# Earlier computation of the third layer's half-precision scale inside the second layer's aggregation, with the adjacency turning split around it

A Trainium2 kernel in raw Bass, reviewed for correctness before it was run.

## The reference

~~~python
import numpy as np
import jax
import jax.numpy as jnp
def _softmax(x, axis=-1):
    return jax.nn.softmax(x, axis=axis)
def _gelu(x):
    return jax.nn.gelu(x, approximate=True)
def _silu(x):
    return jax.nn.silu(x)
def _sigmoid(x):
    return jax.nn.sigmoid(x)
def _layernorm(x, axis=-1, eps=1e-05):
    m = jnp.mean(x, axis=axis, keepdims=True)
    v = jnp.var(x, axis=axis, keepdims=True)
    return (x - m) / jnp.sqrt(v + eps)
def _scatter_add(tgt, idx, src, axis=0):
    return tgt.at[idx].add(src)
def _segment_sum(src, seg, n):
    return jax.ops.segment_sum(src, seg, n)
kernel_name = 'mk_gnn_ffn_d2_gnn_r16_5e4a3f'
def setup_inputs(seed: int=0):
    np.random.seed(seed)
    _w = jnp.asarray
    def _rec_inputs():
        import jax
        import jax.numpy as jnp
        _gk = jax.random.key(seed)
        x = -0.0003713 + 1 * jax.random.normal(jax.random.fold_in(_gk, 1), (3125, 256), jnp.float32)
        _s = jax.random.randint(jax.random.fold_in(_gk, 2), (25000,), 0, 3125, jnp.int32)
        _d = jax.random.randint(jax.random.fold_in(_gk, 3), (25000,), 0, 3125, jnp.int32)
        _loop = jnp.arange(3125, dtype=jnp.int32)
        src = jnp.concatenate([_s, _d, _loop])
        dst = jnp.concatenate([_d, _s, _loop])
        _o = jnp.argsort(dst, stable=True)
        src = src[_o]
        dst = dst[_o]
        return (x, src, dst)
    x, src, dst = _rec_inputs()
    def _L0_gnn_setup():
        import jax, jax.numpy as jnp
        import numpy as np
        N = 3125
        E = 25000
        DIMS = [(256, 512), (512, 512), (512, 256)]
        EPS = 1e-05
        def _sage_bn_relu(h, src, dst, Wl, bl, Wr, gamma, beta):
            agg = jax.ops.segment_sum(h[src], dst, num_segments=N)
            deg = jax.ops.segment_sum(jnp.ones((src.shape[0],), h.dtype), dst, num_segments=N)
            mean_agg = agg / jnp.maximum(deg, 1.0)[:, None]
            out = mean_agg @ Wl + bl + h @ Wr
            mu = out.mean(axis=0)
            var = out.var(axis=0)
            out = (out - mu) * jax.lax.rsqrt(var + EPS) * gamma + beta
            return jax.nn.relu(out)
        key = jax.random.key(seed)
        ks = jax.random.split(key, 2 + 3 * len(DIMS))
        inp = {}
        inp['x'] = jax.random.normal(ks[0], (N, DIMS[0][0]), jnp.float32)
        inp['edge_index'] = jax.random.randint(ks[1], (2, E), 0, N, dtype=jnp.int64)
        for i, (di, do) in enumerate(DIMS):
            s = 1.0 / np.sqrt(di)
            k0, k1, k2 = jax.random.split(ks[2 + i], 3)
            inp[f'Wl{i}'] = jax.random.uniform(k0, (di, do), jnp.float32, -s, s)
            inp[f'bl{i}'] = jax.random.uniform(k1, (do,), jnp.float32, -s, s)
            inp[f'Wr{i}'] = jax.random.uniform(k2, (di, do), jnp.float32, -s, s)
            inp[f'gamma{i}'] = jnp.ones((do,), jnp.float32)
            inp[f'beta{i}'] = jnp.zeros((do,), jnp.float32)
        return inp
    _L0_gnn_all = _L0_gnn_setup()
    _L0_gnn_in = {k: v for k, v in _L0_gnn_all.items() if k in ('Wl0', 'bl0', 'Wr0', 'gamma0', 'beta0', 'Wl1', 'bl1', 'Wr1', 'gamma1', 'beta1', 'Wl2', 'bl2', 'Wr2', 'gamma2', 'beta2')}
    del _L0_gnn_all
    def _L0_ffn_setup():
        import jax, jax.numpy as jnp
        import numpy as np
        DIM = 256
        H = 8
        D = 64
        G = 64
        INNER = H * D
        SCALE = D ** (-0.5)
        key = jax.random.key(seed)
        ks = jax.random.split(key, 12)
        B, N = (4, 1024)
        x = jax.random.normal(ks[0], (B, N, DIM), dtype=jnp.float32)
        s = lambda fan_in: 1.0 / np.sqrt(fan_in)
        W_fx = jax.random.normal(ks[1], (DIM, INNER), dtype=jnp.float32) * s(DIM)
        b_fx = jnp.zeros((INNER,), dtype=jnp.float32)
        W_x = jax.random.normal(ks[2], (DIM, INNER), dtype=jnp.float32) * s(DIM)
        b_x = jnp.zeros((INNER,), dtype=jnp.float32)
        A = jax.random.normal(ks[3], (G, D), dtype=jnp.float32)
        Q, _ = jnp.linalg.qr(A.T)
        W_slice = Q[:, :G].astype(jnp.float32)
        b_slice = jnp.zeros((G,), dtype=jnp.float32)
        W_q = jax.random.normal(ks[4], (D, D), dtype=jnp.float32) * s(D)
        W_k = jax.random.normal(ks[5], (D, D), dtype=jnp.float32) * s(D)
        W_v = jax.random.normal(ks[6], (D, D), dtype=jnp.float32) * s(D)
        W_out = jax.random.normal(ks[7], (INNER, DIM), dtype=jnp.float32) * s(INNER)
        b_out = jnp.zeros((DIM,), dtype=jnp.float32)
        temperature = jnp.ones((1, H, 1, 1), dtype=jnp.float32) * 0.5
        return {'x': x, 'W_fx': W_fx, 'b_fx': b_fx, 'W_x': W_x, 'b_x': b_x, 'W_slice': W_slice, 'b_slice': b_slice, 'W_q': W_q, 'W_k': W_k, 'W_v': W_v, 'W_out': W_out, 'b_out': b_out, 'temperature': temperature}
    _L0_ffn_all = _L0_ffn_setup()
    _L0_ffn_in = {k: v for k, v in _L0_ffn_all.items() if k in ('W_fx', 'b_fx', 'W_x', 'b_x', 'W_slice', 'b_slice', 'W_q', 'W_k', 'W_v', 'W_out', 'b_out', 'temperature')}
    del _L0_ffn_all
    def _L1_gnn_setup():
        import jax, jax.numpy as jnp
        import numpy as np
        N_NODES = 6250
        F_DIM = 256
        NNZ = 100000
        def _prelu(x, a):
            return jnp.where(x >= 0, x, a * x)
        def _hconv(x, W, b, src, dst, n):
            xt = x @ W
            ones = jnp.ones(src.shape, xt.dtype)
            D = jax.ops.segment_sum(ones, src, num_segments=n)
            B = jax.ops.segment_sum(ones, dst, num_segments=n)
            Dinv = jnp.where(D > 0, 1.0 / D, 0.0)
            Binv = jnp.where(B > 0, 1.0 / B, 0.0)
            m = jax.ops.segment_sum(xt[src], dst, num_segments=n) * Binv[:, None]
            out = jax.ops.segment_sum(m[dst], src, num_segments=n) * Dinv[:, None]
            return out + b
        key = jax.random.key(seed)
        k0, k1, k2, k3 = jax.random.split(key, 4)
        x = jax.random.normal(k0, (N_NODES, F_DIM), dtype=jnp.float32)
        edge_index = jax.random.randint(k1, (2, NNZ), 0, N_NODES, dtype=jnp.int32)
        scale = (2.0 / F_DIM) ** 0.5
        W1 = jax.random.normal(k2, (F_DIM, F_DIM), dtype=jnp.float32) * scale
        W2 = jax.random.normal(k3, (F_DIM, F_DIM), dtype=jnp.float32) * scale
        b1 = jnp.zeros((F_DIM,), jnp.float32)
        b2 = jnp.zeros((F_DIM,), jnp.float32)
        a = jnp.full((1,), 0.25, jnp.float32)
        return {'x': x, 'edge_index': edge_index, 'W1': W1, 'b1': b1, 'W2': W2, 'b2': b2, 'a': a}
    _L1_gnn_all = _L1_gnn_setup()
    _L1_gnn_in = {k: v for k, v in _L1_gnn_all.items() if k in ('W1', 'b1', 'W2', 'b2', 'a')}
    del _L1_gnn_all
    def _L1_ffn_setup():
        import jax, jax.numpy as jnp
        import numpy as np
        TOP_K = 2
        LN_EPS = 1e-05
        key = jax.random.key(seed)
        ks = jax.random.split(key, 8)
        B, S, D, E, H = (16, 1024, 256, 8, 1024)
        x = jax.random.normal(ks[0], (B, S, D), dtype=jnp.float32)
        Wr = jax.random.normal(ks[1], (D, E), dtype=jnp.float32) * 0.1
        br = jnp.zeros((E,), dtype=jnp.float32)
        ln_g = jnp.ones((E, D), dtype=jnp.float32)
        ln_b = jnp.zeros((E, D), dtype=jnp.float32)
        W1 = jax.random.normal(ks[2], (E, D, H), dtype=jnp.float32) * (1.0 / np.sqrt(D))
        b1 = jnp.zeros((E, H), dtype=jnp.float32)
        W2 = jax.random.normal(ks[3], (E, H, D), dtype=jnp.float32) * (1.0 / np.sqrt(H))
        b2 = jnp.zeros((E, D), dtype=jnp.float32)
        return {'x': x, 'Wr': Wr, 'br': br, 'ln_g': ln_g, 'ln_b': ln_b, 'W1': W1, 'b1': b1, 'W2': W2, 'b2': b2}
    _L1_ffn_all = _L1_ffn_setup()
    _L1_ffn_in = {k: v for k, v in _L1_ffn_all.items() if k in ('Wr', 'br', 'ln_g', 'ln_b', 'W1', 'b1', 'W2', 'b2')}
    del _L1_ffn_all
    return {'x': x, 'src': src, 'dst': dst, 'L0_gnn_Wl0': _L0_gnn_in['Wl0'], 'L0_gnn_bl0': _L0_gnn_in['bl0'], 'L0_gnn_Wr0': _L0_gnn_in['Wr0'], 'L0_gnn_gamma0': _L0_gnn_in['gamma0'], 'L0_gnn_beta0': _L0_gnn_in['beta0'], 'L0_gnn_Wl1': _L0_gnn_in['Wl1'], 'L0_gnn_bl1': _L0_gnn_in['bl1'], 'L0_gnn_Wr1': _L0_gnn_in['Wr1'], 'L0_gnn_gamma1': _L0_gnn_in['gamma1'], 'L0_gnn_beta1': _L0_gnn_in['beta1'], 'L0_gnn_Wl2': _L0_gnn_in['Wl2'], 'L0_gnn_bl2': _L0_gnn_in['bl2'], 'L0_gnn_Wr2': _L0_gnn_in['Wr2'], 'L0_gnn_gamma2': _L0_gnn_in['gamma2'], 'L0_gnn_beta2': _L0_gnn_in['beta2'], 'L0_ffn_W_fx': _L0_ffn_in['W_fx'], 'L0_ffn_b_fx': _L0_ffn_in['b_fx'], 'L0_ffn_W_x': _L0_ffn_in['W_x'], 'L0_ffn_b_x': _L0_ffn_in['b_x'], 'L0_ffn_W_slice': _L0_ffn_in['W_slice'], 'L0_ffn_b_slice': _L0_ffn_in['b_slice'], 'L0_ffn_W_q': _L0_ffn_in['W_q'], 'L0_ffn_W_k': _L0_ffn_in['W_k'], 'L0_ffn_W_v': _L0_ffn_in['W_v'], 'L0_ffn_W_out': _L0_ffn_in['W_out'], 'L0_ffn_b_out': _L0_ffn_in['b_out'], 'L0_ffn_temperature': _L0_ffn_in['temperature'], 'L1_gnn_W1': _L1_gnn_in['W1'], 'L1_gnn_b1': _L1_gnn_in['b1'], 'L1_gnn_W2': _L1_gnn_in['W2'], 'L1_gnn_b2': _L1_gnn_in['b2'], 'L1_gnn_a': _L1_gnn_in['a'], 'L1_ffn_Wr': _L1_ffn_in['Wr'], 'L1_ffn_br': _L1_ffn_in['br'], 'L1_ffn_ln_g': _L1_ffn_in['ln_g'], 'L1_ffn_ln_b': _L1_ffn_in['ln_b'], 'L1_ffn_W1': _L1_ffn_in['W1'], 'L1_ffn_b1': _L1_ffn_in['b1'], 'L1_ffn_W2': _L1_ffn_in['W2'], 'L1_ffn_b2': _L1_ffn_in['b2']}
def reference(x, src, dst, L0_gnn_Wl0, L0_gnn_bl0, L0_gnn_Wr0, L0_gnn_gamma0, L0_gnn_beta0, L0_gnn_Wl1, L0_gnn_bl1, L0_gnn_Wr1, L0_gnn_gamma1, L0_gnn_beta1, L0_gnn_Wl2, L0_gnn_bl2, L0_gnn_Wr2, L0_gnn_gamma2, L0_gnn_beta2, L0_ffn_W_fx, L0_ffn_b_fx, L0_ffn_W_x, L0_ffn_b_x, L0_ffn_W_slice, L0_ffn_b_slice, L0_ffn_W_q, L0_ffn_W_k, L0_ffn_W_v, L0_ffn_W_out, L0_ffn_b_out, L0_ffn_temperature, L1_gnn_W1, L1_gnn_b1, L1_gnn_W2, L1_gnn_b2, L1_gnn_a, L1_ffn_Wr, L1_ffn_br, L1_ffn_ln_g, L1_ffn_ln_b, L1_ffn_W1, L1_ffn_b1, L1_ffn_W2, L1_ffn_b2):
    import jax
    import jax.numpy as jnp
    def _L0_gnn_ref(x, edge_index, Wl0, bl0, Wr0, gamma0, beta0, Wl1, bl1, Wr1, gamma1, beta1, Wl2, bl2, Wr2, gamma2, beta2):
        import jax, jax.numpy as jnp
        import numpy as np
        N = 3125
        E = 25000
        DIMS = [(256, 512), (512, 512), (512, 256)]
        EPS = 1e-05
        def _sage_bn_relu(h, src, dst, Wl, bl, Wr, gamma, beta):
            agg = jax.ops.segment_sum(h[src], dst, num_segments=N)
            deg = jax.ops.segment_sum(jnp.ones((src.shape[0],), h.dtype), dst, num_segments=N)
            mean_agg = agg / jnp.maximum(deg, 1.0)[:, None]
            out = mean_agg @ Wl + bl + h @ Wr
            mu = out.mean(axis=0)
            var = out.var(axis=0)
            out = (out - mu) * jax.lax.rsqrt(var + EPS) * gamma + beta
            return jax.nn.relu(out)
        src, dst = (edge_index[0], edge_index[1])
        params = [(Wl0, bl0, Wr0, gamma0, beta0), (Wl1, bl1, Wr1, gamma1, beta1), (Wl2, bl2, Wr2, gamma2, beta2)]
        h = x
        for Wl, bl, Wr, g, b in params:
            h = _sage_bn_relu(h, src, dst, Wl, bl, Wr, g, b)
        return h
    def _L0_ffn_ref(x, W_fx, b_fx, W_x, b_x, W_slice, b_slice, W_q, W_k, W_v, W_out, b_out, temperature):
        import jax, jax.numpy as jnp
        import numpy as np
        DIM = 256
        H = 8
        D = 64
        G = 64
        INNER = H * D
        SCALE = D ** (-0.5)
        B, N, _ = x.shape
        fx_mid = (x @ W_fx + b_fx).reshape(B, N, H, D).transpose(0, 2, 1, 3)
        x_mid = (x @ W_x + b_x).reshape(B, N, H, D).transpose(0, 2, 1, 3)
        temp = jnp.clip(temperature, 0.1, 5.0)
        slice_weights = jax.nn.softmax((x_mid @ W_slice + b_slice) / temp, axis=-1)
        slice_norm = slice_weights.sum(axis=2)
        slice_token = jnp.einsum('bhnc,bhng->bhgc', fx_mid, slice_weights)
        slice_token = slice_token / (slice_norm[..., None] + 1e-05)
        q = slice_token @ W_q
        k = slice_token @ W_k
        v = slice_token @ W_v
        attn = jax.nn.softmax(jnp.einsum('bhgc,bhkc->bhgk', q, k) * SCALE, axis=-1)
        out_slice = jnp.einsum('bhgk,bhkc->bhgc', attn, v)
        out_x = jnp.einsum('bhgc,bhng->bhnc', out_slice, slice_weights)
        out_x = out_x.transpose(0, 2, 1, 3).reshape(B, N, INNER)
        return out_x @ W_out + b_out
    def _L1_gnn_ref(x, edge_index, W1, b1, W2, b2, a):
        import jax, jax.numpy as jnp
        import numpy as np
        N_NODES = 6250
        F_DIM = 256
        NNZ = 100000
        def _prelu(x, a):
            return jnp.where(x >= 0, x, a * x)
        def _hconv(x, W, b, src, dst, n):
            xt = x @ W
            ones = jnp.ones(src.shape, xt.dtype)
            D = jax.ops.segment_sum(ones, src, num_segments=n)
            B = jax.ops.segment_sum(ones, dst, num_segments=n)
            Dinv = jnp.where(D > 0, 1.0 / D, 0.0)
            Binv = jnp.where(B > 0, 1.0 / B, 0.0)
            m = jax.ops.segment_sum(xt[src], dst, num_segments=n) * Binv[:, None]
            out = jax.ops.segment_sum(m[dst], src, num_segments=n) * Dinv[:, None]
            return out + b
        src, dst = (edge_index[0], edge_index[1])
        n = x.shape[0]
        h = _prelu(_hconv(x, W1, b1, src, dst, n), a)
        h = _hconv(h, W2, b2, src, dst, n) + x
        return _prelu(h, a)
    def _L1_ffn_ref(x, Wr, br, ln_g, ln_b, W1, b1, W2, b2):
        import jax, jax.numpy as jnp
        import numpy as np
        TOP_K = 2
        LN_EPS = 1e-05
        B, S, D = x.shape
        N = B * S
        xt = x.reshape(N, D)
        logits = xt @ Wr + br
        probs = jax.nn.softmax(logits, axis=-1)
        top_p, top_idx = jax.lax.top_k(probs, TOP_K)
        weights = top_p / top_p.sum(axis=-1, keepdims=True)
        mu = xt.mean(axis=-1, keepdims=True)
        var = ((xt - mu) ** 2).mean(axis=-1, keepdims=True)
        xn = (xt - mu) * jax.lax.rsqrt(var + LN_EPS)
        xe = xn[None, :, :] * ln_g[:, None, :] + ln_b[:, None, :]
        h = jax.nn.gelu(jnp.einsum('end,edh->enh', xe, W1) + b1[:, None, :], approximate=False)
        y = jnp.einsum('enh,ehd->end', h, W2) + b2[:, None, :]
        y_tok = jnp.transpose(y, (1, 0, 2))
        sel = jnp.take_along_axis(y_tok, top_idx[:, :, None], axis=1)
        out = (weights[:, :, None] * sel).sum(axis=1)
        return out.reshape(B, S, D)
    edge_index = jnp.stack([src, dst])
    x = x + _L0_gnn_ref(_layernorm(x, axis=-1), edge_index, L0_gnn_Wl0, L0_gnn_bl0, L0_gnn_Wr0, L0_gnn_gamma0, L0_gnn_beta0, L0_gnn_Wl1, L0_gnn_bl1, L0_gnn_Wr1, L0_gnn_gamma1, L0_gnn_beta1, L0_gnn_Wl2, L0_gnn_bl2, L0_gnn_Wr2, L0_gnn_gamma2, L0_gnn_beta2)
    x = x + _L0_ffn_ref(_layernorm(x, axis=-1)[None], L0_ffn_W_fx, L0_ffn_b_fx, L0_ffn_W_x, L0_ffn_b_x, L0_ffn_W_slice, L0_ffn_b_slice, L0_ffn_W_q, L0_ffn_W_k, L0_ffn_W_v, L0_ffn_W_out, L0_ffn_b_out, L0_ffn_temperature)[0]
    x = x + _L1_gnn_ref(_layernorm(x, axis=-1), edge_index, L1_gnn_W1, L1_gnn_b1, L1_gnn_W2, L1_gnn_b2, L1_gnn_a)
    x = x + _L1_ffn_ref(_layernorm(x, axis=-1)[None], L1_ffn_Wr, L1_ffn_br, L1_ffn_ln_g, L1_ffn_ln_b, L1_ffn_W1, L1_ffn_b1, L1_ffn_W2, L1_ffn_b2)[0]
    return x
_drawn_inputs = setup_inputs
def setup_inputs(seed=0):
    import zlib
    import numpy as np
    out = dict(_drawn_inputs(seed))
    spreads = {'L0_gnn_gamma0': (1.0, 0.2),
     'L0_gnn_beta0': (0.0, 0.1),
     'L0_gnn_gamma1': (1.0, 0.2),
     'L0_gnn_beta1': (0.0, 0.1),
     'L0_gnn_gamma2': (1.0, 0.2),
     'L0_gnn_beta2': (0.0, 0.1),
     'L0_ffn_b_fx': (0.0, 0.1),
     'L0_ffn_b_x': (0.0, 0.591),
     'L0_ffn_b_slice': (0.0, 0.8),
     'L0_ffn_b_out': (0.0, 0.1),
     'L0_ffn_temperature': (0.5, 0.6),
     'L1_gnn_b1': (0.0, 0.1),
     'L1_gnn_b2': (0.0, 0.1),
     'L1_ffn_br': (0.0, 0.1),
     'L1_ffn_ln_g': (1.0, 0.2),
     'L1_ffn_ln_b': (0.0, 0.297),
     'L1_ffn_b1': (0.0, 0.307),
     'L1_ffn_b2': (0.0, 0.1)}
    factors = {'L0_gnn_bl0': 8.0,
     'L0_gnn_bl1': 8.0,
     'L0_gnn_bl2': 8.0,
     'L0_ffn_W_x': 6.377,
     'L0_ffn_W_slice': 6.522,
     'L0_ffn_W_q': 8.0,
     'L0_ffn_W_k': 8.0}
    for name, (base, spread) in spreads.items():
        noise = np.random.default_rng([zlib.crc32(name.encode()), seed]).standard_normal(out[name].shape)
        drawn = base * np.exp(spread * noise) if base else spread * noise
        out[name] = jnp.asarray(drawn.astype(out[name].dtype))
    for name, factor in factors.items():
        out[name] = (out[name] * factor).astype(out[name].dtype)
    return out
~~~

## The kernel before

This version passed the check below.

Parts that the change does not touch are left out, as marked.

~~~python
import concourse.bass as bass
from concourse import mybir
from contextlib import ExitStack, contextmanager
P = 128
N = 3125
EDGES = 53125
F = 256
HID = 512
T = -(-N // P)
TAIL = N - (T - 1) * P
BT = 5
NB = T // BT
BC = BT * P
TURNS = 3
XT = -(-TURNS * BT * BC // (2 * 256))
HB = BC // 2
LAST = N - (NB - 1) * BC - HB
EC = -(-EDGES // P)
GQ = 8
GE = GQ * P
NG = EC // GQ
RW = 512
ER = EC * P // RW
RQ = RW // P
LOOK = 4
GROUP = GQ * 16
AROW = T * BC
ZW = 2000
ASIZE = NB * P * AROW
EPS = 1e-5
LN_SCALE = 1024.0
BN_BOUND = 56.0
SCOL = 340
HEADS, DH, G = 8, 64, 64
EXPERTS, EH = 8, 1024
CAP = 256
CHUNKS = (2 * N + EXPERTS * (CAP - 1)) // CAP
SLOTS = CHUNKS * CAP
CT = CAP // P
SC = SLOTS // P
TR = 4 * P
EK = EH // P
EV = EK + 4
fp32, fp16, i32, u32 = mybir.dt.float32, mybir.dt.float16, mybir.dt.int32, mybir.dt.uint32
ALU, ACT, AX = mybir.AluOpType, mybir.ActivationFunctionType, mybir.AxisListType
class Order:
    def __init__(self, eng, sem):
        self.eng, self.sem, self.base, self.n, self.turn, self.per = eng, sem, 0, 0, None, 0
    def mark(self, ins):
        ins.then_inc(self.sem, 1)
        self.n += 1
    def settle(self):
        if self.turn is None:
            self.eng.wait_ge(self.sem, self.base + self.n)
# ... lines 55 to 72 left out
def build(nc, x, src, dst, w, out):
    ctx = ExitStack()
    with ctx:
        def sb(name, shape, dt=fp32):
            return ctx.enter_context(nc.sbuf_tensor(name, shape, dt))
        def sem(name):
            return ctx.enter_context(nc.semaphore(name))
        def dram(name, shape, dt):
            return nc.dram_tensor(name, shape, dt, kind="Internal").ap()
# ... lines 82 to 132 left out
        ps = ctx.enter_context(nc.psum_tensor("ps", [P, 8, 512], fp32))
# ... lines 134 to 314 left out
        DIMS = [(2, 4), (4, 4), (4, 2)]
        PASSES = [1, 2, 1]
        FIRST = [0, NB, 3 * NB, 4 * NB]
# ... lines 318 to 411 left out
        def _(pool):
# ... lines 413 to 465 left out
            pool.wait_ge(ent[1][5], NB * 8 + 1)
            pool.dma_start(wr3, w["L0_gnn_Wr2"].rearrange("(d p) f -> p d f", p=P)).then_inc(w2_in, 16)
            pool.dma_start(wl3, w["L0_gnn_Wl2"].rearrange("(d p) f -> p d f", p=P)).then_inc(w2_in, 16)
            pool.wait_ge(chunk_used[NB - 1], FIRST[3] + 1)
            pool.wait_ge(agg[2][0], 2 * NB + 2)
# ... lines 471 to 527 left out
        def _(act):
# ... lines 529 to 532 left out
            for l in range(3):
                act.sem_inc(ent[l][1], 1)
                act.sem_inc(ent[l][4], 1)
                act.sem_inc(ent[l][6], 1 if l == 0 else 4)
            act.wait_ge(zero_ready, 1)
            for b in range(NB):
# ... lines 539 to 555 left out
            def products_done(b, fo):
                rps, rdone = ent[0][5:7]
                wait(rps, b * 4 + (fo + 2))
                k = 2 * (fo % 2)
                nc.scalar.activation(two(tfeat[:, fo, nodes(b)]), ps[:, k:k + 2, 0:HB],
                                     ACT.Identity, bias=vec[0][:, 0, fo:fo + 1]).then_inc(rdone, 1)
            def half_nodes(b, h):
                return bass.ds(b * BC + h * HB, HB)
            def half_relu(l, b, h):
                nfo = DIMS[l][1]
                if not isinstance(b, int) or b > 0:
                    wait(ent[l][5], (b - 1) * (2 * nfo) + ((h + 1) * nfo + 1))
                for f in range(4):
                    nc.scalar.activation(feat[:, f, h * HB:(h + 1) * HB], tfeat[:, f, half_nodes(b, h)], ACT.Relu,
                                         bias=bn_k[:, 3, f:f + 1], scale=bn_k[:, 0, f:f + 1]).then_inc(ent[l][0], 1)
            def half_done(l, b, h, c=HB):
                nfo = DIMS[l][1]
                rps, rdone = ent[l][5:7]
                for fo in range(nfo):
                    n = h * nfo + fo
                    wait(rps, b * (2 * nfo) + (n + 2))
                    nc.scalar.activation(tfeat[:, fo, bass.ds(b * BC + h * HB, c)], ps[:, 4 + n % 4, 0:c],
                                         ACT.Identity, bias=vec[l][:, 0, fo:fo + 1]).then_inc(rdone, 1)
            ln_sqrt(1)
# ... lines 580 to 584 left out
            with act.Fori(0, NB) as b:
# ... lines 586 to 589 left out
                wait(rps, b * 4 + 1)
                nc.scalar.activation(feat[:, 0:2, :], ps[:, 0:4, :].rearrange("p (f k) c -> p f (k c)", f=2)[:, :, 0:BC], ACT.Copy).then_inc(tcopied, 1)
                for fo in range(4):
                    products_done(b, fo)
# ... lines 594 to 602 left out
            def store_turned(n):
                sb_, db, s = n // NB, n % NB, n % TURNS
                wait(ad_turned[s], 16 * BT * (n // TURNS + 1))
                act.dma_start(ad[:, sb_, db * BT * BC:(db + 1) * BT * BC], turned[s].rearrange("p i c -> p (i c)")).then_inc(ad_out[s], 16)
            def turn_adjacency(first, end):
                for n in range(first, end):
                    sb_, db, s = n // NB, n % NB, n % TURNS
                    if n >= TURNS:
                        wait(ad_out[s], 16 * (n // TURNS))
                    for j in range(BT):
                        t = sb_ * BT + j
                        act.dma_start_transpose(turned[s][:, :, j * P:(j + 1) * P], at[:, db, t * BC:(t + 1) * BC]).then_inc(ad_turned[s], 16)
                    if n >= 1:
                        store_turned(n - 1)
                if end == NB * NB:
                    store_turned(end - 1)
            for l in (1, 2):
                rows, hi, lo, tps, tcopied, rps, rdone = ent[l]
                nfo = DIMS[l][1]
                hh, _ = halves(HID)
                wait(bn_done, l)
                wait(sc_ready, l)
                def high_rows(b, tiles):
                    for i in tiles:
                        wait(tps, b * BT + (i + 2))
                        t = bass.ds(b * BT + i, 1)
                        if l == 1:
                            nc.scalar.activation(hh[:, t, :], ps[:, i % 4:i % 4 + 1, :], ACT.Copy, scale=scale_of(1)[:, 0:1]).then_inc(hi, 1)
                        else:
                            nc.scalar.activation(halves(F)[0][:, t, :], ps[:, i % 4:i % 4 + 1, 0:F], ACT.Copy, scale=scale_of(2)[:, 0:1]).then_inc(hi, 1)
                def enter_block(b, last):
                    half_relu(l, b, 1)
                    high_rows(b, (0, 1))
                    half_done(l, b, 0)
                    high_rows(b, (2, 3))
                    if not last:
                        half_relu(l, b + 1, 0)
                    high_rows(b, (4,))
                    half_done(l, b, 1, LAST if last else HB)
                half_relu(l, 0, 0)
                enter_block(0, False)
                with act.Fori(1, NB - 1) as b:
                    enter_block(b, False)
                enter_block(NB - 1, True)
                if l == 1:
                    turn_adjacency(0, NB * NB)
                    wait(c_sum, 1)
                    nc.scalar.activation(w3norm, ps[:, 7, SCOL - 1:SCOL], ACT.Sqrt, scale=float(HID)).then_inc(c_norm, 1)
                bn_sqrt(2 + l, nfo)
            rows, lo, tps = ent[3]
            wait(bn_done, 3)
            with act.Fori(0, NB) as b:
                wait(tps, b * BT + 1)
                for f in range(2):
                    nc.scalar.activation(feat[:, f, :], tfeat[:, f, nodes(b)], ACT.Relu,
                                         bias=bn_k[:, 3, f:f + 1], scale=bn_k[:, 0, f:f + 1]).then_inc(rows, 1)
            act.sem_inc(f_tcp, 1)
            act.sem_inc(f_swc, 2)
            for s in (conv[2], r_tcp, e_gelu):
                act.sem_inc(s, 1)
            ln_sqrt(5)
            def transposed_copy(b, i, tps, tcp, bank, columns, base=0):
                wait(tps, b * BT + (base + BT + i + 1))
                nc.scalar.activation(columns, ps[:, bank, 0:F].rearrange("p (f c) -> p f c", f=2), ACT.Copy).then_inc(tcp, 1)
            def f_copy(t, i):
                wait(f_tps, t + 1)
                nc.scalar.activation(feat[:, 0:2, i * P:(i + 1) * P], ps[:, 7, 0:F].rearrange("p (f c) -> p f c", f=2), ACT.Copy).then_inc(f_tcp, 1)
            def f_exps(t, i):
                wait(f_sub, t + 2)
                nc.scalar.activation(logit[:, i % 3, :], logit[:, i % 3, :], ACT.Exp).then_inc(f_exp, 1)
            def f_weights(t, i):
                wait(f_used, t + (BT + 1))
                nc.scalar.activation(tfeat[:, :, bass.ds(t * P, P)], ps[:, 2 + i % 2, :].rearrange("p (k c) -> p k c", k=4), ACT.Copy).then_inc(f_swc, 1)
            three_stages(act.Fori(1, NB), f_copy, f_exps, f_weights)
            wait(f_dve, 7)
            nc.scalar.activation(att, att, ACT.Exp, scale=DH ** -0.5).then_inc(f_act, 1)
            wait(f_swc, T + 2)
            with act.Fori(0, NB) as b:
                for i in range(BT):
                    wait(f_rps, b * BT + (i + 1))
                    nc.scalar.activation(feat[:, :, i * P:(i + 1) * P], tfeat[:, :, bass.ds(b * BC + i * P, P)], ACT.Copy).then_inc(f_slot, 1)
            ln_sqrt(6)
            wait(c_sum, 2)
            nc.scalar.activation(wnorm, ps[:, 7, 200:202], ACT.Sqrt, scale=float(F)).then_inc(c_norm, 1)
            def conv_rows(k):
                _, tps, tcp, xps, hi, _ = conv
                def copy(t, i):
                    wait(tps, t + (k * T + BT + 1))
                    nc.scalar.activation(feat[:, 0:2, i * P:(i + 1) * P], ps[:, i % 2, 0:F].rearrange("p (f c) -> p f c", f=2), ACT.Copy).then_inc(tcp, 1)
                def high(t, i):
                    wait(xps, t + (k * T + 1))
# ... lines 694 to 706 left out
            with act.Fori(0, NB) as b:
# ... lines 708 to 711 left out
                for i in range(BT):
                    transposed_copy(b, i, r_tps, r_tcp, 5 + i % 2, feat[:, 0:2, i * P:(i + 1) * P])
                wait(e_xn, b * BT + BT)
                act.dma_start(xn_rows[bass.ds(b * BC, BC), :].rearrange("(t p) d -> p t d", p=P), xn[:, blk, :]).then_inc(xn_stored, 16)
# ... lines 716 to 725 left out
        def _(dve):
            o = Order(dve, dve_order)
            V = nc.vector
# ... lines 729 to 734 left out
            def step(ins):
                o.mark(ins)
                o.settle()
            dve.wait_ge(edges_in, 16 * 6)
            step(V.tensor_scalar(eint[:, 2, :], eint[:, 0, :], 7, None, ALU.arith_shift_right))
            o.mark(V.tensor_copy(eflt[:, 0:3, :], eint[:, 0:3, :]))
            o.settle()
            step(V.tensor_scalar(eflt[:, 3, :], eflt[:, 1, :], float(BC), None, ALU.is_ge))
            for k in range(2, NB):
# ... lines 744 to 766 left out
            for d in range(2):
                V.tensor_tensor(wxs[:, d, :].rearrange("p (h g) -> p h g", h=HEADS), ps[:, 5 + d, :].rearrange("p (h g) -> p h g", h=HEADS),
                                rtemp.unsqueeze(2).to_broadcast([P, HEADS, G]), ALU.mult).then_inc(fold_dve, 1)
            o.settle()
            o.mark(V.tensor_tensor(slice_bias[:, :].rearrange("p (h g) -> p h g", h=HEADS), bias_raw.rearrange("p (h g) -> p h g", h=HEADS),
                                   rtemp[0:1, :].unsqueeze(2).to_broadcast([1, HEADS, G]), ALU.mult))
# ... lines 773 to 794 left out
            def normalized(dst_ap, t, rows=xrows):
                return V.tensor_scalar(dst_ap, rows[:, bass.ds(t, 1), :].rearrange("p o c -> p (o c)"), ln_mv[:, bass.ds(t, 1), 0], ln_r[:, bass.ds(t, 1)],
                                       ALU.subtract, ALU.mult)
            def half_scale(k, cols):
                own = scale_of(k)
                V.tensor_reduce(own[:, 2:3], amax[:, 0:cols], AX.X, ALU.max).then_inc(sc_col, 1)
                dve.wait_ge(sc_row, k)
                step(V.tensor_reduce(sc1[:, 0:1], ps[0:1, 7, SCOL:SCOL + P], AX.X, ALU.max))
# ... lines 803 to 806 left out
                V.reciprocal(own[:, 0:1], own[:, 1:2]).then_inc(sc_ready, 1)
            def bn_bound(l):
                o.mark(V.scalar_tensor_tensor(out=amax[:, 0:4], in0=vec[l][:, 1, :], scalar=-1.0, in1=vec[l][:, 1, :], op0=ALU.mult, op1=ALU.max))
                o.mark(V.scalar_tensor_tensor(out=amax[:, 4:8], in0=vec[l][:, 2, :], scalar=-1.0, in1=vec[l][:, 2, :], op0=ALU.mult, op1=ALU.max))
                o.settle()
                step(V.scalar_tensor_tensor(out=amax[:, 0:4], in0=amax[:, 0:4], scalar=BN_BOUND, in1=amax[:, 4:8], op0=ALU.mult, op1=ALU.add))
            def block_releases():
                o.mark(V.tensor_copy(row_group, row_group_i))
                for b in range(NB):
                    o.mark(V.scalar_tensor_tensor(out=ejunk[0][0:ER, 0:RW].rearrange("p (a c) -> p a c", a=RQ), in0=eflt[:, 3, :].rearrange("p (a c) -> p a c", a=RQ),
                                                  scalar=float(b), in1=ones[0:ER, :].unsqueeze(1).to_broadcast([ER, RQ, P]), op0=ALU.is_equal, op1=ALU.mult,
                                                  accum_out=in_block[:, b:b + 1]))
                    o.settle()
                step(V.tensor_scalar(in_block, in_block, 0.5, None, ALU.is_ge))
                V.tensor_scalar(in_block, in_block, row_group, None, ALU.mult).then_inc(keys_dve, 1)
# ... lines 822 to 832 left out
            def edges_of(i, first):
                for s in range(LOOK):
                    dve.wait_ge(krow_in[s], 16 * (i + 1) if first else i * 16 + 16)
                    g = i * LOOK + s
                    for q in range(GQ):
                        key1 = ekey[:, g * GQ + q:g * GQ + q + 1] if first else ekey[:, bass.ds(i * (LOOK * GQ) + s * GQ + q, 1)]
                        ins = V.scalar_tensor_tensor(out=ejunk[q], in0=krow[:, s, :], scalar=key1, in1=weight_ps[:, GE - P - q * P:2 * GE - P - q * P],
                                                     op0=ALU.is_equal, op1=ALU.mult, accum_out=ecount[:, s, q:q + 1])
                    ins.then_inc(compared, 1)
                    four = slice(g * GQ, g * GQ + GQ) if first else bass.ds(i * (LOOK * GQ) + s * GQ, GQ)
                    dve.wait_ge(compared, (s + 1) if first else i * LOOK + (s + 1))
                    step(V.scalar_tensor_tensor(out=eshift[:, s, :], in0=ecount[:, s, :], scalar=float(GE + 1), in1=espare[:, four], op0=ALU.is_ge, op1=ALU.mult))
                    o.mark(V.tensor_scalar(evalue[:, four], ecount[:, s, :], float(GE), None, ALU.min))
# ... lines 846 to 850 left out
            layernorm_stats(1)
            o.settle()
            block_releases()
            rows, hi, lo, tps, tcopied, rps, rdone = ent[0]
# ... lines 855 to 869 left out
            for l in range(3):
# ... lines 871 to 873 left out
                rdone = ent[l][6]
                dve.wait_ge(rdone, NB * 4 + 1 if l == 0 else NB * 2 * nfo + 4)
                inv = 1.0 / LN_SCALE if l == 0 else scale_of(l)[:, 1:2]
                def column_stats(b, fo, width):
                    dve.wait_ge(odone, b * nfo + (fo + 2))
                    for h in range(2):
                        c = HB if h == 0 else width
                        o.mark(V.bn_stats(bn_st[:, fo, bass.ds(b * 2 + h, 1), :].rearrange("p a s -> p (a s)"),
                                          tfeat[:, fo, bass.ds(b * BC + h * HB, c)]))
                def aggregated(b, width):
                    if l == 0:
                        dve.wait_ge(deg, b + 1)
                        d2 = two(deginv[:, nodes(b)])
                        step(V.tensor_scalar(d2, ps[:, 4:6, 0:HB], 1.0, None, ALU.max))
                        dve.nop(nofuse=True)
                        V.reciprocal(deginv[:, nodes(b)], deginv[:, nodes(b)]).then_inc(degdone, 1)
                        dve.wait_ge(degdone, b + 2)
                        if b == NB - 1:
                            step(V.memset(deginv[:, N:], 0.0))
                    if l < 2:
                        dve.wait_ge(ops, b * nfo + 1)
                    for k in range(np_):
                        for j in range(2):
                            if j == 0:
                                dve.wait_ge(first_summed, b * np_ + (FIRST[l] + k + 1))
                            else:
                                dve.wait_ge(chunk_used[NB - 1], b * np_ + (FIRST[l] + k + 2))
                            V.scalar_tensor_tensor(out=two(feat[:, 2 * k + j, :]), in0=ps[:, 2 * j:2 * j + 2, 0:HB], scalar=inv,
                                                   in1=two(deginv[:, nodes(b)]), op0=ALU.mult, op1=ALU.mult).then_inc(mean, 1)
                    for fo in range(nfo):
                        if l < 2:
                            dve.wait_ge(ops, b * nfo + (fo + 2))
                            k = 4 + 2 * (fo % 2)
                            V.tensor_tensor(two(tfeat[:, fo, nodes(b)]), ps[:, k:k + 2, 0:HB], two(tfeat[:, fo, nodes(b)]), ALU.add).then_inc(odone, 1)
                        else:
                            dve.wait_ge(mean, b * 2 + (fo + 3))
                            V.tensor_tensor(tfeat[:, fo, nodes(b)], feat[:, fo, :], tfeat[:, fo, nodes(b)], ALU.add).then_inc(odone, 1)
                        if fo >= 1:
                            column_stats(b, fo - 1, width)
                    column_stats(b, nfo - 1, width)
                def sum_tables(b, q):
                    n = b * NB + q
                    dve.wait_ge(chunk_in[q], 16 * (b + 1))
                    dve.wait_ge(odd_in[n % 2], 16 * (n // 2 + 1))
                    V.tensor_tensor(chunk_flat[q], chunk_flat[q], odd_chunk[n % 2], ALU.add).then_inc(tables_summed, 1)
                if l == 0:
                    dve.wait_ge(w0_in, 16 * 11)
                    bn_bound(0)
                    half_scale(1, 4)
                    for b in range(NB):
                        if b:
                            aggregated(b - 1, HB)
                        for q in range(NB):
                            sum_tables(b, q)
                else:
                    with o.loop(NB - 1, 2 * nfo) as b:
                        aggregated(b, HB)
                    if l == 1:
                        o.settle()
                        dve.wait_ge(w2_in, 32)
                        V.scalar_tensor_tensor(out=feat[:, :, :].rearrange("p a b -> p (a b)")[:, 0:1024], in0=wr[:, 1024:2048], scalar=1.0, in1=wr[:, 1024:2048],
                                               op0=ALU.mult, op1=ALU.mult, accum_out=w3square).then_inc(c_square, 1)
                        dve.wait_ge(c_square, 1)
                        dve.wait_ge(c_norm, 1)
                        bn_bound(1)
                        step(V.tensor_scalar(amax[:, 0:4], amax[:, 0:4], w3norm, None, ALU.mult))
                        half_scale(2, 4)
                aggregated(NB - 1, LAST)
                o.settle()
                for fo in range(nfo):
                    o.mark(V.bn_aggr(bn_mv[:, fo, :], bn_st[:, fo, :, :].rearrange("p a s -> p (a s)")))
                o.settle()
                V.tensor_scalar(bn_k[:, 0, 0:nfo], bn_mv[:, 0:nfo, 1], EPS, None, ALU.add).then_inc(ln_var, 1)
                dve.wait_ge(ln_std, 2 + l)
                step(V.reciprocal(bn_k[:, 2, 0:nfo], bn_k[:, 1, 0:nfo]))
                step(V.tensor_tensor(bn_k[:, 0, 0:nfo], bn_k[:, 2, 0:nfo], vec[l][:, 1, 0:nfo], ALU.mult))
                step(V.tensor_tensor(bn_k[:, 1, 0:nfo], bn_mv[:, 0:nfo, 0], bn_k[:, 0, 0:nfo], ALU.mult))
                V.tensor_tensor(bn_k[:, 3, 0:nfo], vec[l][:, 2, 0:nfo], bn_k[:, 1, 0:nfo], ALU.subtract).then_inc(bn_done, 1)
                if l == 0:
                    rows, hi, lo, tps, tcopied, rps, rdone = ent[1]
                    hh, hl = halves(HID)
                    dve.wait_ge(sc_ready, 1)
                    with dve.Fori(0, NB) as b:
                        for i in range(BT):
                            dve.wait_ge(hi, b * BT + (i + 2))
                            t = bass.ds(b * BT + i, 1)
                            V.scalar_tensor_tensor(out=hl[:, t, :], in0=ps[:, i % 4:i % 4 + 1, :], scalar=scale_of(1)[:, 0:1], in1=hh[:, t, :],
                                                   op0=ALU.mult, op1=ALU.subtract).then_inc(lo, 1)
                elif l == 1:
                    rows, hi, lo, tps, tcopied, rps, rdone = ent[2]
                    hh, hl = halves(F)
                    dve.wait_ge(sc_ready, 2)
                    with dve.Fori(0, NB) as b:
                        for i in range(BT):
                            dve.wait_ge(hi, b * BT + (i + 2))
                            t = bass.ds(b * BT + i, 1)
                            V.scalar_tensor_tensor(out=hl[:, t, :], in0=ps[:, i % 4:i % 4 + 1, 0:F], scalar=scale_of(2)[:, 0:1], in1=hh[:, t, :],
                                                   op0=ALU.mult, op1=ALU.subtract).then_inc(lo, 1)
                else:
                    rows, lo, tps = ent[3]
                    dve.wait_ge(x_in, 48)
                    def add_gnn(t, i):
                        dve.wait_ge(tps, t + 2)
                        r = bass.ds(t, 1)
                        V.tensor_tensor(xrows[:, r, :], ps[:, i % 4:i % 4 + 1, 0:F], xrows[:, r, :], ALU.add).then_inc(lo, 1)
                    def gnn_stats(t, i):
# ... lines 980 to 1059 left out
            for k in range(2):
                V.scalar_tensor_tensor(out=late[:, 1024:1536], in0=wr[:, 1024 + k * 512:1536 + k * 512], scalar=1.0, in1=wr[:, 1024 + k * 512:1536 + k * 512],
                                       op0=ALU.mult, op1=ALU.mult, accum_out=wsquare[:, k:k + 1]).then_inc(c_square, 1)
                dve.wait_ge(c_square, k + 2)
            dve.wait_ge(c_norm, 2)
            step(V.tensor_copy(amax[:, 0:1], wnorm[:, 0:1]))
            half_scale(3, 1)
# ... lines 1067 to 1258 left out
        def _(pe):
            M = nc.tensor.matmul
# ... lines 1261 to 1287 left out
            def products(b):
                rps, rdone = ent[0][5:7]
                for fo in range(4):
                    k = 2 * (fo % 2)
                    pe.wait_ge(rdone, b * 4 + (fo if fo >= 2 else 1))
                    for h in range(2):
                        for d in range(2):
                            ins = M(ps[:, k + h, 0:HB], wr2[:, d, fo * P:(fo + 1) * P], feat[:, d, h * HB:(h + 1) * HB], start=(d == 0), stop=(d == 1))
                    ins.then_inc(rps, 1)
            def half_products(l, b, h, weights, c=HB):
                nfo = DIMS[l][1]
                rps, rdone = ent[l][5:7]
                for fo in range(nfo):
                    n = h * nfo + fo
                    pe.wait_ge(rdone, b * (2 * nfo) + (n + 1))
                    for d in range(4):
                        ins = M(ps[:, 4 + n % 4, 0:c], weights[:, d, fo * P:(fo + 1) * P], feat[:, d, h * HB:h * HB + c], start=(d == 0), stop=(d == 3))
                    ins.then_inc(rps, 1)
            def enter_block(l, b, tile_rows, weights, last=HB):
                rows, _, lo = ent[l][0:3]
                for h, tiles in ((0, (0, 1)), (1, (2, 3, 4))):
                    pe.wait_ge(rows, b * 8 + (4 * h + 4))
                    for i in tiles:
                        pe.wait_ge(lo, b * BT + (2 if i == 4 else 1))
                        tile_rows(i)
                    half_products(l, b, h, weights, HB if h == 0 else last)
            pe.wait_ge(keys_dve, 3)
            nc.tensor.transpose(ps[0:NB, 0, 0:ER], in_block, ident[0:ER, 0:ER]).then_inc(fold_pe, 1)
# ... lines 1316 to 1321 left out
            with pe.Fori(0, NB) as b:
# ... lines 1323 to 1330 left out
                products(b)
            def nothing_between(q):
                pass
            def aggregate(l, b, k, width, last=HB, between=nothing_between):
                n = b * PASSES[l] + (FIRST[l] + k)
                hh, hl = halves(width)
                if l == 0:
                    pe.wait_ge(agg[0][2], b * 4 + 1)
                for q in range(NB):
                    if l == 0:
                        pe.wait_ge(tables_summed, b * NB + (q + 1))
                    else:
                        pe.wait_ge(chunk_in[q], n * 16 + 16)
                    order = [(s, f) for s in range(BT) for f in range(2)]
                    for s, f in (sorted(order, key=lambda sf: sf[1]) if q in (0, NB - 1) else order):
                        t = q * BT + s
                        if l == 0 and f == 0:
                            if t == 0:
                                pe.wait_ge(degdone, b + 1)
                            if s == 0:
                                for j in range(BT):
                                    for h, c in ((0, HB), (1, last)):
                                        ins = M(ps[:, 4 + h, 0:c], ones16[:, :], chunk[q][:, j, h * HB:h * HB + c],
                                                start=(t + j == 0), stop=(t + j == T - 1))
                                if q == NB - 1:
# ... lines 1356 to 1358 left out
                        for part in (hh, hl):
                            for h, c in ((0, HB), (1, last)):
                                ins = M(ps[:, 2 * f + h, 0:c], part[:, t, (2 * k + f) * P:(2 * k + f + 1) * P], chunk[q][:, s, h * HB:h * HB + c],
                                        start=(t == 0 and part is hh), stop=(t == T - 1 and part is hl))
                        if t == T - 1 and f == 0:
                            ins.then_inc(first_summed, 1)
                    ins.then_inc(chunk_used[q], 1)
                    between(q)
            def mean_products(l, b, nfi, nfo):
                mean, ops, odone = agg[l]
                pe.wait_ge(mean, (b + 1) * (2 * PASSES[l]) + 2)
                if l == 0:
                    pe.wait_ge(degdone, b + 2)
                for fo in range(nfo):
                    pe.wait_ge(odone, b * nfo + (fo if fo >= 2 else 1))
                    k = 4 + 2 * (fo % 2)
                    for h in range(2):
                        for d in range(nfi):
                            ins = M(ps[:, k + h, 0:HB], wl2[:, d, fo * P:(fo + 1) * P], feat[:, d, h * HB:(h + 1) * HB],
                                    start=(d == 0), stop=(d == nfi - 1))
                    ins.then_inc(ops, 1)
            def scale_across(k):
                pe.wait_ge(sc_col, k)
                M(ps[0:1, 7, SCOL:SCOL + P], scale_of(k)[:, 2:3], ident[:, :], start=True, stop=True).then_inc(sc_row, 1)
            def scale_spread(k):
                pe.wait_ge(sc_pow, k)
                M(ps[:, 7, SCOL + P:SCOL + P + 1], ones[0:1, :], sc1[:, 2:3], start=True, stop=True).then_inc(sc_all, 1)
            def half_scale(k):
                scale_across(k)
                scale_spread(k)
            pe.wait_ge(ent[0][1], T + 1)
            pe.wait_ge(ent[0][2], T + 1)
            pe.wait_ge(ent[0][6], NB * 4 + 1)
            pe.wait_ge(w0_in, 16 * 11)
            half_scale(1)
            with pe.Fori(0, NB - 1) as b:
                aggregate(0, b, 0, F)
                mean_products(0, b, 2, 4)
            aggregate(0, NB - 1, 0, F, LAST)
            mean_products(0, NB - 1, 2, 4)
            pe.wait_ge(agg[0][2], NB * 4 + 1)
            rows, hi, lo, tps, tcopied, rps, rdone = ent[1]
            pe.wait_ge(wr1_in, 16)
            pe.wait_ge(sc_ready, 1)
            def turned_rows(i):
                for f in range(4):
                    ins = nc.tensor.transpose(ps[:, i % 4, f * P:(f + 1) * P], feat[:, f, i * P:(i + 1) * P], ident[:, :])
                ins.then_inc(ent[1][3], 1)
            with pe.Fori(0, NB - 1) as b:
                enter_block(1, b, turned_rows, wr2)
            enter_block(1, NB - 1, turned_rows, wr2, LAST)
            pe.wait_ge(lo, T + 1)
            pe.wait_ge(rdone, NB * 8 + 4)
            pe.wait_ge(wl1_in, 16)
            with pe.Fori(0, NB - 1) as b:
                aggregate(1, b, 0, HID)
                aggregate(1, b, 1, HID)
                mean_products(1, b, 4, 4)
            def next_scale(q):
                if q == 1:
                    pe.wait_ge(w2_in, 32)
                    pe.wait_ge(c_square, 1)
                    M(ps[:, 7, SCOL - 1:SCOL], ones[:, :], w3square, start=True, stop=True).then_inc(c_sum, 1)
                elif q == 2:
                    scale_across(2)
                elif q == 3:
                    scale_spread(2)
            aggregate(1, NB - 1, 0, HID, LAST, next_scale)
            aggregate(1, NB - 1, 1, HID, LAST)
            mean_products(1, NB - 1, 4, 4)
            rows, hi, lo, tps, tcopied, rps, rdone = ent[2]
            pe.wait_ge(agg[1][2], NB * 4 + 1)
            pe.wait_ge(sc_ready, 2)
            def weighted_rows(i):
                for d in range(4):
                    ins = M(ps[:, i % 4, 0:F], feat[:, d, i * P:(i + 1) * P], wl3[:, d, :], start=(d == 0), stop=(d == 3))
                ins.then_inc(ent[2][3], 1)
            with pe.Fori(0, NB - 1) as b:
                enter_block(2, b, weighted_rows, wr3)
            enter_block(2, NB - 1, weighted_rows, wr3, LAST)
            pe.wait_ge(rdone, NB * 4 + 4)
            pe.wait_ge(lo, T + 1)
            with pe.Fori(0, NB - 1) as b:
                aggregate(2, b, 0, F)
            aggregate(2, NB - 1, 0, F, LAST)
            rows, lo, tps = ent[3]
            pe.wait_ge(agg[2][0], NB * 2 + 2)
            with pe.Fori(0, NB) as b:
                pe.wait_ge(rows, b * 2 + 2)
                for i in range(BT):
                    pe.wait_ge(lo, b * BT + (2 if i == 4 else 1))
                    for f in range(2):
                        ins = nc.tensor.transpose(ps[:, i % 4, f * P:(f + 1) * P], feat[:, f, i * P:(i + 1) * P], ident[:, :])
                    ins.then_inc(tps, 1)
            pe.sem_inc(f_used, BT)
            pe.sem_inc(f_rps, BT)
            pe.sem_inc(conv[1], BT)
            pe.sem_inc(r_tps, BT)
            pe.sem_inc(e_yps, 2)
            pe.wait_ge(f_dve, 1)
            pe.wait_ge(lo, T + 1)
            for k in range(2):
                M(ps[:, 4 + k, :], zero_row[:, 0:P], zero_row, start=True, stop=False)
            M(ps[:, 0, :], ones[0:1, :], slice_bias[:, :], start=True, stop=True).then_inc(f_lg, 1)
            def f_turn(t, i):
                pe.wait_ge(f_rows, t + 1)
                pe.wait_ge(f_tcp, t + 1)
                for f in range(2):
                    ins = nc.tensor.transpose(ps[:, 7, f * P:(f + 1) * P], urow[:, i, f * P:(f + 1) * P], ident[:, :])
                ins.then_inc(f_tps, 1)
            def f_logits(t, i):
                pe.wait_ge(f_tcp, t + 2)
                pe.wait_ge(f_sub, t + (2 - before(i)))
                for d in range(2):
                    ins = M(ps[:, i % 2, :], feat[:, d, i * P:(i + 1) * P], wxs[:, d, :], start=(d == 0), stop=(d == 1))
                ins.then_inc(f_lg, 1)
            def f_tokens(t, i):
# ... lines 1476 to 1521 left out
            with pe.Fori(0, NB) as b:
                for i in range(BT):
                    pe.wait_ge(f_slot, b * BT + (i + 1))
                    pe.wait_ge(f_x, b * BT + (2 if i == 4 else 1))
                    for k in range(4):
                        ins = M(ps[:, i % 4, 0:F], feat[:, k, i * P:(i + 1) * P], pmat[:, k, :], start=(k == 0), stop=(k == 3))
                    ins.then_inc(f_rps, 1)
            def turned(b, i, rows, tps, tcp, base=0):
# ... lines 1530 to 1549 left out
            pe.wait_ge(f_x, T + 1)
            pe.wait_ge(c_square, 3)
            M(ps[:, 7, 200:202], ones[:, :], wsquare, start=True, stop=True).then_inc(c_sum, 1)
            def conv_sums(b, c):
# ... lines 1554 to 1645 left out
_INS = ["x", "src", "dst"]
def kernel(**inputs):
# ... lines 1648 to 1653 left out
    for name, value in inputs.items():
        a = _np.ascontiguousarray(value)
        arrays[name] = a
        aps[name] = nc.dram_tensor(name, a.shape, _mybir.dt.from_np(a.dtype), kind="ExternalInput").ap()
    out = nc.dram_tensor("out", (N, F), _mybir.dt.float32, kind="ExternalOutput").ap()
# ... lines 1659 to 1663 left out
~~~

## The change

The scale for layer 2's fp16 rows needs the norm of `wl3`: a square sum on VectorE, a ones-matmul on TensorE and a square root on ScalarE. It then needs a max across partitions. The change moves this chain from the last block of layer 1's aggregation to blocks 0 to 2, so that its latency hides under matmuls and `sc_ready` reaches 2 well before layer 2 starts. ScalarE therefore turns only the first `NB + 1` adjacency blocks before the square root and the rest after it. The block loops of layer 1 on TensorE and VectorE are unrolled in Python so that single blocks can carry the extra steps.

~~~diff
--- before.py
+++ after.py
@@ -644,11 +644,12 @@
                 with act.Fori(1, NB - 1) as b:
                     enter_block(b, False)
                 enter_block(NB - 1, True)
                 if l == 1:
-                    turn_adjacency(0, NB * NB)
+                    turn_adjacency(0, NB + 1)
                     wait(c_sum, 1)
                     nc.scalar.activation(w3norm, ps[:, 7, SCOL - 1:SCOL], ACT.Sqrt, scale=float(HID)).then_inc(c_norm, 1)
+                    turn_adjacency(NB + 1, NB * NB)
                 bn_sqrt(2 + l, nfo)
             rows, lo, tps = ent[3]
             wait(bn_done, 3)
             with act.Fori(0, NB) as b:
@@ -924,21 +925,25 @@
                         if b:
                             aggregated(b - 1, HB)
                         for q in range(NB):
                             sum_tables(b, q)
+                elif l == 1:
+                    aggregated(0, HB)
+                    o.settle()
+                    dve.wait_ge(w2_in, 32)
+                    V.scalar_tensor_tensor(out=feat[:, :, :].rearrange("p a b -> p (a b)")[:, 0:1024], in0=wr[:, 1024:2048], scalar=1.0, in1=wr[:, 1024:2048],
+                                           op0=ALU.mult, op1=ALU.mult, accum_out=w3square).then_inc(c_square, 1)
+                    dve.wait_ge(c_square, 1)
+                    aggregated(1, HB)
+                    dve.wait_ge(c_norm, 1)
+                    bn_bound(1)
+                    step(V.tensor_scalar(amax[:, 0:4], amax[:, 0:4], w3norm, None, ALU.mult))
+                    half_scale(2, 4)
+                    for b in range(2, NB - 1):
+                        aggregated(b, HB)
                 else:
                     with o.loop(NB - 1, 2 * nfo) as b:
                         aggregated(b, HB)
-                    if l == 1:
-                        o.settle()
-                        dve.wait_ge(w2_in, 32)
-                        V.scalar_tensor_tensor(out=feat[:, :, :].rearrange("p a b -> p (a b)")[:, 0:1024], in0=wr[:, 1024:2048], scalar=1.0, in1=wr[:, 1024:2048],
-                                               op0=ALU.mult, op1=ALU.mult, accum_out=w3square).then_inc(c_square, 1)
-                        dve.wait_ge(c_square, 1)
-                        dve.wait_ge(c_norm, 1)
-                        bn_bound(1)
-                        step(V.tensor_scalar(amax[:, 0:4], amax[:, 0:4], w3norm, None, ALU.mult))
-                        half_scale(2, 4)
                 aggregated(NB - 1, LAST)
                 o.settle()
                 for fo in range(nfo):
                     o.mark(V.bn_aggr(bn_mv[:, fo, :], bn_st[:, fo, :, :].rearrange("p a s -> p (a s)")))
@@ -1409,24 +1414,23 @@
             enter_block(1, NB - 1, turned_rows, wr2, LAST)
             pe.wait_ge(lo, T + 1)
             pe.wait_ge(rdone, NB * 8 + 4)
             pe.wait_ge(wl1_in, 16)
-            with pe.Fori(0, NB - 1) as b:
-                aggregate(1, b, 0, HID)
-                aggregate(1, b, 1, HID)
-                mean_products(1, b, 4, 4)
-            def next_scale(q):
+            def next_square(q):
                 if q == 1:
                     pe.wait_ge(w2_in, 32)
                     pe.wait_ge(c_square, 1)
                     M(ps[:, 7, SCOL - 1:SCOL], ones[:, :], w3square, start=True, stop=True).then_inc(c_sum, 1)
+            def next_scale(q):
+                if q == 1:
+                    scale_across(2)
                 elif q == 2:
-                    scale_across(2)
-                elif q == 3:
                     scale_spread(2)
-            aggregate(1, NB - 1, 0, HID, LAST, next_scale)
-            aggregate(1, NB - 1, 1, HID, LAST)
-            mean_products(1, NB - 1, 4, 4)
+            for b in range(NB):
+                last = LAST if b == NB - 1 else HB
+                aggregate(1, b, 0, HID, last, next_square if b == 1 else next_scale if b == 2 else nothing_between)
+                aggregate(1, b, 1, HID, last)
+                mean_products(1, b, 4, 4)
             rows, hi, lo, tps, tcopied, rps, rdone = ent[2]
             pe.wait_ge(agg[1][2], NB * 4 + 1)
             pe.wait_ge(sc_ready, 2)
             def weighted_rows(i):
~~~

## The check

The check is the build for the chip, then a run in the instruction-level simulator with its race detector on. The run must end, and the outputs must be finite and agree with the reference within bounds. The ways it can end:

A. it passes
B. a data race: two accesses to the same memory (SBUF, PSUM or DRAM) that nothing orders, a PSUM bank conflict among them
C. a semaphore race: a wait that different increments can meet, or an increment or clear that is not ordered with a wait and can change what the wait sees
D. deadlock or hang: instructions wait on each other for ever, whether the build finds the cycle, the simulator stops, or the run times out
E. NaN or inf turns up in an output or on the way
F. wrong values: finite, but they differ from the reference by more than the check allows
G. a read of memory that was never written or still holds another tile's data, or an access out of bounds
H. the build refuses the kernel: no space, an operand or instruction that the hardware rules do not allow, or a check of the builder such as low-precision accumulation
I. the chip stops the program with an error

## The review, before the run

Constants: NB = 5, BT = 5, T = 25, HB = 320, LAST = 245, SCOL = 340. For layer 1, `nfo` = 4 and PASSES = 2.

**Deadlock.**
- The chain is: VectorE `aggregated(0)` → `c_square`; TensorE block 1, pass 0, q = 1 → `c_sum`; ScalarE → `c_norm`; VectorE after `aggregated(1)` → `sc_col`; TensorE block 2, q = 1 and q = 2. Each wait looks only at earlier work.
- `aggregated(1)` needs `mean_products(1, 1)`, which TensorE reaches without `c_norm`.
- `w2_in` depends on `pool.wait_ge(ent[1][5], NB * 8 + 1)`, met when layer 1's entry products end, before block 0. The Pool lines in front of it are not shown.

**Adjacency turning.** The first call issues n = 0..5 and stores 0..4. The second starts at n = 6, stores 5 there and stores 24 at the end. For n = 6, `wait(ad_out[s], 16 * (n // TURNS))` asks for 32, which stores 0 and 3 supply. The counts are unchanged.

**`feat` as scratch.** The square writes `feat` columns 0:1024 after `aggregated(0)`. That block waited for `ops` ≥ 5, so all four product groups have finished reading. `dve.wait_ge(c_square, 1)` orders the scratch write before block 1's means. Safe.

**Scale storage.** `scale_of(1)[:, 1:2]` is still read after `half_scale(2, 4)`. The old code did the same in its last block, so the two scales are separate.

**Order counter, indices and numerics.** Plain calls with Python integers were already used in layer 0 and for the last block. Arithmetic and accumulation order are unchanged.

**PSUM bank 7.** This bank holds three things: columns 0:320 of `mean_products` for odd `fo` (banks 6 and 7), column 339 for the square sum, and columns 340:469 for the scale exchange.

- `next_square` write: it waits for `c_square`, which follows every VectorE read of block 0's bank 7. Safe.
- `scale_across(2)` and `scale_spread(2)`: `sc_col` follows `c_norm`, and block 2's means follow the VectorE reads. Safe.
- ScalarE's read `nc.scalar.activation(w3norm, ps[:, 7, SCOL - 1:SCOL], ACT.Sqrt, ...)`: it starts after `c_sum` and signals `c_norm`. What must wait for it is the next TensorE write to bank 7.

In the old code VectorE waited for `c_norm` before `aggregated(NB - 1)`. TensorE also waited for `sc_col` at q = 2 of the same pass. The read was therefore finished before that block's `mean_products`.

Now `aggregated(1, HB)` stands before `dve.wait_ge(c_norm, 1)`. TensorE finishes block 1 and runs `mean_products(1, 1, 4, 4)`. Its waits are `mean` ≥ 10 and `odone` ≥ 5, 5, 6, 7, and VectorE supplies all of them without `c_norm`. At `fo` = 1 and 3 it writes `ps[:, 7, 0:HB]` on all partitions. VectorE's `tensor_tensor` then reads the same bank.

Nothing orders either access with ScalarE's read. ScalarE may still be in `turn_adjacency(0, NB + 1)`, held by `ad_turned` or `ad_out`. TensorE's first wait that proves the read finished is its `sc_col` wait in block 2.

The bytes are disjoint (column 339 against 0:320), and a start flag clears bits rather than data, so the value would probably survive. The Trainium skill's PSUM page says, however, that two engines in one bank and quadrant collide even at disjoint columns, and asks for ordering by bank.

In time the gap is wide: eight chunks of 40 matmuls lie between `c_sum` and those products. A detector that looks only at actual overlap, or only at bytes, could stay silent. One that follows semaphore order by bank reports the pair.

Least trust: ScalarE's square-root read of bank 7 against block 1's `mean_products`.

A 0.30, B 0.60, C 0.02, D 0.03, E 0.01, F 0.02, G 0.01, H 0.01, I 0.00

Forecast: B.

## The result

The version failed with a data race.

~~~text
PsumBankConflict: PSUM bank conflict (core 0): PE WRITE(ps) and the earlier Activation READ(ps) both use PSUM bank 7, partitions 0-31, and nothing orders them: the earlier instruction is Activation instruction #241 and engine PE is only synchronized with Activation instructions through #205. Two engines may not access one 2048-byte PSUM bank within the same 32-partition quadrant at the same time, reads included and whether or not their bytes overlap (here partitions 0-127 on Activation and 0-127 on PE): the bank is one single-ported RAM per partition and the hardware does not arbitrate. On trn2 the NEFF runs to completion and NRT reports TRAINIUM_NC_ERROR_TYPE_PSUM_COLLISION (NRT_EXEC_COMPLETED_WITH_ERR, code 1004), a colliding read can return corrupted data and a colliding Activation or DVE write is mostly dropped; measured for every pairing of a PE write, an Activation read or write and a DVE read or write in one block, clean across quadrants and across banks. Order the two with a semaphore wait, or put them on different banks. (neuron-cc's scheduler fences such pairs, in a pass concourse does not run; Tile serializes the accesses to each PSUM bank.)
Prior Instruction I-3371 : ACT Activation wait:S[conv_squares_summed]>=1 out=[dt.float32@amax_set+24:[[25, 128], [1, 1]]] in=[dt.float32@ps_set+3923:[[4096, 128], [1, 1]], 0, 512, 0] func=ActivationFunctionType.Sqrt  update:S[conv_norms]++1
Current Instruction I-10478 :  PE Matmult out=[dt.float32@ps_set+3584:[[4096, 128], [1, 320]]] in=[dt.float32@feat_set+320:[[2560, 128], [1, 320]], dt.float32@wl_set+128:[[2048, 128], [1, 128]]] start_tensor_calc=True stop_tensor_calc=False tile_size=(128, 128) tile_position=(0, 0) 
~~~

## The repair

A later version passed the same check. Against the failing version:

~~~diff
--- before.py
+++ after.py
@@ -639,22 +639,22 @@
                         half_relu(l, b + 1, 0)
                     high_rows(b, (4,))
                     half_done(l, b, 1, LAST if last else HB)
                 half_relu(l, 0, 0)
                 enter_block(0, False)
                 with act.Fori(1, NB - 1) as b:
                     enter_block(b, False)
                 enter_block(NB - 1, True)
                 if l == 1:
-                    turn_adjacency(0, NB + 1)
+                    turn_adjacency(0, NB + 3)
                     wait(c_sum, 1)
                     nc.scalar.activation(w3norm, ps[:, 7, SCOL - 1:SCOL], ACT.Sqrt, scale=float(HID)).then_inc(c_norm, 1)
-                    turn_adjacency(NB + 1, NB * NB)
+                    turn_adjacency(NB + 3, NB * NB)
                 bn_sqrt(2 + l, nfo)
             rows, lo, tps = ent[3]
             wait(bn_done, 3)
             with act.Fori(0, NB) as b:
                 wait(tps, b * BT + 1)
                 for f in range(2):
                     nc.scalar.activation(feat[:, f, :], tfeat[:, f, nodes(b)], ACT.Relu,
                                          bias=bn_k[:, 3, f:f + 1], scale=bn_k[:, 0, f:f + 1]).then_inc(rows, 1)
             act.sem_inc(f_tcp, 1)
@@ -1423,18 +1423,20 @@
             def next_scale(q):
                 if q == 1:
                     scale_across(2)
                 elif q == 2:
                     scale_spread(2)
             for b in range(NB):
                 last = LAST if b == NB - 1 else HB
                 aggregate(1, b, 0, HID, last, next_square if b == 1 else next_scale if b == 2 else nothing_between)
                 aggregate(1, b, 1, HID, last)
+                if b == 1:
+                    pe.wait_ge(c_norm, 1)
                 mean_products(1, b, 4, 4)
             rows, hi, lo, tps, tcopied, rps, rdone = ent[2]
             pe.wait_ge(agg[1][2], NB * 4 + 1)
             pe.wait_ge(sc_ready, 2)
             def weighted_rows(i):
                 for d in range(4):
                     ins = M(ps[:, i % 4, 0:F], feat[:, d, i * P:(i + 1) * P], wl3[:, d, :], start=(d == 0), stop=(d == 3))
                 ins.then_inc(ent[2][3], 1)
             with pe.Fori(0, NB - 1) as b:
~~~

## Which parts matter

Each of these was run through the same check:

- only the part of the repair at lines 648 to 651 (from `turn_adjacency(0, NB + 1)`) of the failing version: failed with a data race, as before
- only the part of the repair at lines 1432 to 1432 (from `mean_products(1, b, 4, 4)`) of the failing version: passed the check

## Why

**The fault.** Two accesses to PSUM bank 7 in block 1 of layer 1 have no semaphore between them.

The first is ScalarE's square root, `nc.scalar.activation(w3norm, ps[:, 7, SCOL - 1:SCOL], ACT.Sqrt, ...)`. It reads column 339 of the bank. The message gives its input as `ps_set+3923`, and 7 × 512 + 339 = 3923.

The second is a TensorE matmul that writes `ps_set+3584`, 320 columns wide, which is bank 7 from column 0. Its operands are `feat_set+320` and `wl_set+128` with `start_tensor_calc=True`. In `mean_products` that is `fo` = 1 (k = 4 + 2 × 1 = 6), `h` = 1, `d` = 0.

**Which block.** In TensorE's order, block 0's products precede the matmul that increments `c_sum`, and the square root waits for `c_sum`. Block 0 is therefore safe. From block 2, pass 0, q = 1 onward, TensorE has waited for `sc_col` ≥ 2, which VectorE reaches only after `c_norm`. That leaves block 1.

**Why nothing orders them.** After the `c_sum` matmul, the waits of TensorE up to the end of `mean_products(1, 1, 4, 4)` are on `chunk_in`, `mean` and `odone`. VectorE supplies the last two from `aggregated(1, HB)`, which the change placed ahead of `dve.wait_ge(c_norm, 1)`. The code that issues the chunk loads is not shown, but the message shows that they bring no order with the square root either.

Before the change, VectorE waited for `c_norm` before the means of the block that carried the square. TensorE also waited for `sc_col` at q == 2 of that same pass. Both orderings disappeared when `scale_across(2)` moved to block 2 and the wait moved behind `aggregated(1, HB)`.

**The numbers in the message.** TensorE is synchronized with ScalarE through #205, and the square root is #241. `turn_adjacency(0, NB + 1)` issues 6 × 5 = 30 transposes and stores n = 0 to 4, which makes 35 instructions. 205 + 35 + 1 = 241. This fits TensorE's last knowledge of ScalarE being the end of layer 1's entry phase, provided the tool counts those DMAs and not the waits. That proviso is an inference.

The bytes are disjoint, and the message lists the read as the earlier access. The report rests on missing order within one bank and quadrant.

**The repair.** The lines that matter are these:

`if b == 1:`
`pe.wait_ge(c_norm, 1)`

They stand just before `mean_products(1, b, 4, 4)`. The run with this part alone passed. `c_norm` is incremented by the square-root instruction itself, so its read is complete before TensorE writes bank 7. VectorE's later read of that bank waits for `ops`, which those products increment, so it is ordered too. This is a real cure, because it adds the missing dependency.

The wait cannot deadlock through TensorE. The `c_sum` increment is earlier in TensorE's own order, in pass 0 of the same block.

Changing `NB + 1` to `NB + 3` in the two `turn_adjacency` calls has nothing to do with the fault. That part alone failed as before. It only moves two more turned blocks ahead of the square root.

**Not settled.** No run shown measures how long TensorE stalls on the new wait, or what the `NB + 3` split does to time. None shows whether the two accesses ever overlap in time.

## On a chip

It could do harm, but only if the accesses meet in time: the Trainium skill's PSUM page says two engines in one bank and quadrant collide even at disjoint columns, ending with status 1004 and possibly corrupting the read. Here a corrupted read would spoil `w3norm` and with it the layer-2 scale. By the code, eight chunks of 40 matmuls lie between the `c_sum` matmul and those products, so ScalarE would have to be held long in `turn_adjacency`; no chip run is shown.

## The review in hindsight

The review chose the right letter and named both accesses. The deciding step was to ask what must wait for ScalarE's read, and not only what the read waits for. Listing the waits of `mean_products(1, 1, 4, 4)` (`mean` ≥ 10, `odone` ≥ 5, 5, 6, 7) and finding that VectorE supplies them all before `dve.wait_ge(c_norm, 1)` showed the missing edge. Comparing with the old code showed which ordering had been lost.

The 0.30 left on a pass came from doubt whether the detector works by overlap in time, by bytes, or by semaphore order per bank. The message settles that: it says "nothing orders them" and "whether or not their bytes overlap". The review has no real flaw beyond that hedge.

## What to carry to other kernels

When a step is moved earlier in a pipeline, list for each PSUM bank it touches the next access by any other engine, read or write, and find the wait that proves the moved access finished. An ordering that came for free from a later wait can vanish when that wait moves to another block. Judge PSUM by bank and quadrant rather than by columns: here column 339 against columns 0 to 319 of one bank was enough for the check to fail. The cure was a wait on the reader's own completion semaphore, placed before the next write to the bank.
